# A change to a kernel

A Trainium2 kernel in raw Bass. Each change is traced through the code before it is run; then its result is given, and at the end why.

## The inputs

From the reference program:

~~~python
kernel_name = 'mk_prb_d2_jaxref_r8_3bb18f'
~~~

The reference program's inputs, by name, type and shape:

~~~text
L0_attn_x: float32 [8, 512, 128]
L0_attn_ddlerp_w: float32 [128, 128]
L0_attn_mix_r: float32 [128]
L0_attn_mix_k: float32 [128]
L0_attn_mix_v: float32 [128]
L0_attn_mix_g: float32 [128]
L0_attn_mix_w: float32 [128]
L0_attn_r_w: float32 [128, 128]
L0_attn_k_w: float32 [128, 128]
L0_attn_v_w: float32 [128, 128]
L0_attn_g_w: float32 [128, 128]
L0_attn_w_w: float32 [128, 128]
L0_attn_out_w: float32 [128, 128]
L0_attn_gn_weight: float32 [128]
L0_attn_gn_bias: float32 [128]
L0_ffn_w_qr: float32 [4, 128]
L0_ffn_w_kvr: float32 [4, 128]
L0_ffn_w_q: float32 [4, 512, 128]
L0_ffn_w_kv: float32 [4, 1024, 128]
L0_ffn_w_out: float32 [4, 128, 512]
L0_ffn_null_kv: float32 [2, 4, 8, 1, 64]
L0_ffn_null_token: float32 [1, 1, 128]
L1_attn_W_in: float32 [128, 136]
L1_attn_b_in: float32 [136]
L1_attn_W_g: float32 [136, 8]
L1_attn_b_g: float32 [8]
L1_attn_W_out: float32 [136, 128]
L1_attn_b_out: float32 [128]
L1_ffn_Wq: float32 [128, 2560]
L1_ffn_Wkv: float32 [128, 5120]
L1_ffn_Ws: float32 [128, 40]
L1_ffn_Wd: float32 [128, 40]
L1_ffn_Wo: float32 [64, 640]
~~~

## The kernel

This version passes the check below. Parts that the changes do not touch are left out, as marked.

~~~python
from contextlib import ExitStack
import concourse.bass as bass
from concourse import mybir
F32 = mybir.dt.float32
I32 = mybir.dt.int32
ALU = mybir.AluOpType
ACT = mybir.ActivationFunctionType
X = mybir.AxisListType.X
P = 128
B, T, D = 8, 512, 128
NT = T // P
LN_EPS = 1e-5
AH, ADH = 16, 8
GN_EPS = 0.00064
NPAIR = 4
G, NQ, NK = 4, 128, 64
H, DH = 8, 64
HP = H // 2
# ... lines 19 to 22 left out
E, TOPK = 5, 3
KINDS = 3
CW = H * DH
SCALE = DH ** -0.5
# ... lines 27 to 32 stand in the diff
        self.banks, self.filled_sem, self.freed = banks, filled, freed
        self.at = {name: n for n, (name, _) in enumerate(units)}
        self.reader = [reader for _, reader in units]
    def bank(self, name):
        return self.banks[self.at[name] % len(self.banks)]
    def filled(self, name):
        return self.filled_sem, self.at[name] + 1
    def _read(self, n):
        who = self.reader[n]
        return self.freed[who], sum(1 for r in self.reader[:n + 1] if r == who)
    def free_for(self, name):
        n = self.at[name] - len(self.banks)
        return self._read(n) if n >= 0 else None
    def free_sem(self, name):
        return self.freed[self.reader[self.at[name]]]
    def was_read(self, name):
        return self._read(self.at[name])
def chunk_kind(c):
    return c // (KINDS * E), c // E % KINDS, c % E
def l0_slots():
# ... lines 53 to 55 left out
    more = [[("kv", 1)], [("wsum", 0)], [("scan", 1)], [("prod", 1)], [("kv", 2)], [("wsum", 1)],
            [("scan", 2)], [("prod", 2)]]
# ... lines 58 to 64 stand in the diff
    for g in range(G):
        a.append([("vwe", g)] + more.get(4 * g, []))
        a.append([("o", g)] + ([("pt", g + 1)] if g + 1 < G else []) + more.get(4 * g + 1, []))
# ... lines 68 to 94 stand in the diff
    for s, w in zip(l1, weight):
        while k < len(l0) and k < done / total * len(l0) + 0.5:
# ... lines 97 to 103 left out
def layers(nc, x, ddw, mixes, projw, gnw, gnb, qkr, wqn, wkn, wvn, won, nkT, nvT, null_token,
           winT, winT8, wcat, wg, wg8, bin_, bin8, bg, wout, wout9, wqkv, wsd, wor, out):
    ctx = ExitStack()
    with ctx:
        def sb(name, shape, dt=F32):
            return ctx.enter_context(nc.sbuf_tensor(name, shape, dt))
# ... lines 110 to 116 stand in the diff
        r_d = nc.dram_tensor("r_scratch", (D, T), F32, kind="Internal").ap()
        ident = sb("ident", [P, P])
# ... lines 119 to 138 left out
        wor_s = sb("wor_s", [P, 3, D])
# ... lines 140 to 144 left out
        xTp = sb("xTp", [P, T + 1])
# ... lines 146 to 180 left out
        x1 = sb("x1", [P, NT, D])
# ... lines 182 to 185 left out
        wins = sb("wins", [P, NT * 2 * H * E])
        yg = sb("yg", [P, E * CW])
        qk = sb("qk", [P, 2, HP, T])
        vv = sb("vv", [P, NT, CW])
        pr = sb("pr", [P, 3, T])
        beat = pr[:, 1, 0:NT * 2 * H * (E - 1)]
        pt = sb("pt", [P, 2, NT, P])
        oo = sb("oo", [P, 2, CW])
        zT = sb("zT", [P, 3, P])
        nmax = sb("nmax", [P, NATT])
        den = sb("den", [P, NATT])
        rden = sb("rden", [P, NATT])
# ... lines 198 to 202 left out
        lw = sb("lw", [P, 4 * B])
        MAGIC = 0x5F3759DF
# ... lines 205 to 223 stand in the diff
        r_fill = ssem("r_fill"); r_act = ssem("r_act"); r_dve = ssem("r_dve")
        yT_fill = ssem("yT_fill"); yT_read = ssem("yT_read"); att_fill = ssem("att_fill")
# ... lines 226 to 230 left out
        sel_ready = ssem("sel_ready"); selT_ready = ssem("selT_ready")
        smt_done = ssem("smt_done"); sig_ready = ssem("sig_ready")
# ... lines 233 to 247 stand in the diff
        p_units += [(f"fold{k}", "act") for k in range(4 * G)]
        p_units += [("u", "act"), ("nvw", "act"), ("wf", "act"), ("ws9", "act"), ("wmisc", "dve")]
# ... lines 250 to 259 left out
        RB = Banks(bank[5:7], r_fill, {"act": r_act, "dve": r_dve}, r_units)
        NBK = bank[7]
# ... lines 262 to 284 stand in the diff
        stage["wv"] = vv[:, :, :].rearrange("p a b -> p (a b)").rearrange("p (g c f) -> p g c f", g=G, c=HP)
        stage["wo"] = yg[:, 0:2048].rearrange("p (g c f) -> p g c f", g=G, c=HP)
# ... lines 287 to 292 left out
        xt_ev = ax
# ... lines 294 to 341 left out
        def _(sp):
            sp.dma_start(qkr_s[:, :], qkr).then_inc(p_ldw, 16)
            for b in range(B):
                src, k = (xa, b) if b < 4 else (xb, b - 4)
# ... lines 346 to 360 left out
            for b in range(B):
                src, k = (xa, b) if b < 4 else (xb, b - 4)
                sp.wait_ge(p_xn, NT * (b + 1))
# ... lines 364 to 377 stand in the diff
                sp.sem_clear(range(lo_sem, hi_sem + 1))
                sp.sem_clear(it_end)
                sp.sem_inc(it_go, 1)
            next_step()
# ... lines 382 to 388 stand in the diff
                                 posT_d[one].rearrange("a p n -> (a p) n")).then_inc(ld_posT, 16)
# ... lines 390 to 398 stand in the diff
                                 two.unsqueeze(1).broadcast_to((AH, ADH, 2 * T))).then_inc(s[q % 2], 16)
                def l0_vre():
# ... lines 401 to 408 left out
                def l0_wsum(q):
                    if q + 2 < NPAIR:
                        sp.wait_ge(ot_done, q + 1)
# ... lines 412 to 433 stand in the diff
        def _(gp):
            gp.memset(ident[:, :], 0.0).then_inc(p_cst, 1)
# ... lines 436 to 445 left out
            gp.memset(dec[:, 0:1], 0.0).then_inc(p_cst, 1)
            gp.memset(st9[:, :], 1.0).then_inc(p_cst, 1)
# ... lines 448 to 454 stand in the diff
                    gp.wait_ge(*RB.was_read("k"))
                gp.wait_ge(vb_in[q % 2], 16 * (q // 2 + 1))
# ... lines 457 to 488 left out
            def l0_x1():
                gp.wait_ge(base_s, 2)
# ... lines 491 to 526 stand in the diff
                run(st, BODY)
# ... lines 528 to 530 left out
        def _(act):
            act.preload_act_table_set("exp_and_others")
# ... lines 533 to 539 stand in the diff
                act.wait_ge(*PB.filled(f"fold{k}"))
                g, which = k // 4, k % 4
                dst, scale = (A_s, SCALE) if which < 2 else (M_s, 1.0)
# ... lines 543 to 565 left out
            def l0_kwe():
                copy("k", RB, kf[:, :], RB.bank("k")[:, :])
                act.wait_ge(*RB.filled("w"))
                act.activation(dec[:, 1:T], RB.bank("w")[:, 1:T], ACT.Tanh, scale=0.5).then_inc(r_act, 1)
# ... lines 570 to 589 left out
                copy(f"o{g}", RB, ob[:, g, :], RB.bank(f"o{g}")[:, 0:D])
# ... lines 591 to 597 stand in the diff
                act.activation(sg[:, :], zg[:, :], ACT.Exp, scale=-1.0).then_inc(ex_s, 1)
                act.wait_ge(*YB.filled("gt"))
# ... lines 600 to 635 stand in the diff
                run(st, BODY)
# ... lines 637 to 639 left out
        def _(pe):
            def open_(banks, unit):
                f = banks.free_for(unit)
                if f is not None:
                    pe.wait_ge(*f)
                return banks.bank(unit)
# ... lines 646 to 651 left out
            for b in range(B):
                bk = open_(PB, f"xT{b}")
                pe.wait_ge(p_xn, NT * (b + 1))
                src, k = (xa, b) if b < 4 else (xb, b - 4)
# ... lines 656 to 694 left out
            for t in range(NT):
                mm = pe.transpose(LG[:, t * 64:(t + 1) * 64], cum[:, t * P:(t + 1) * P], ident[0:64, 0:64])
# ... lines 697 to 703 stand in the diff
                bk = open_(RB, "vrkw"[m])
# ... lines 705 to 795 left out
            def l0_scat():
# ... lines 797 to 799 left out
                for t in range(NT):
                    for g in range(G):
# ... lines 802 to 811 stand in the diff
                bk = open_(TB, "gates")
                pe.wait_ge(*TB.was_read("xT"))
# ... lines 814 to 819 left out
            def l1_chunk(n):
                if n < NCHUNK:
                    t, kind, e = chunk_kind(n)
# ... lines 823 to 895 stand in the diff
            with pe.Fori(0, B - 1) as i:
# ... lines 897 to 900 left out
        def _(dve):
# ... lines 902 to 906 left out
            for b in range(B):
                for k in range(2):
                    last = dve.tensor_copy(wr_pad[:, b, k * 32 + b * G:k * 32 + (b + 1) * G], qkr_s[:, k * G:(k + 1) * G])
            last.then_inc(p_blk, 1)
            dve.wait_ge(p_ldx, 16 * B)
            def batch(b):
                src, k = (xa, b) if b < 4 else (xb, b - 4)
                return src[:, k * T:(k + 1) * T]
            for b in range(B):
                for t in range(NT):
                    last = dve.bn_stats(stats[:, b * NT + t, :], batch(b)[:, t * D:(t + 1) * D])
# ... lines 918 to 989 left out
            def l0_kwe():
                dve.wait_ge(*RB.filled("k"))
                lerp(4)
# ... lines 993 to 1038 left out
            def l0_soft():
                dve.wait_ge(soft, 1)
                dve.wait_ge(*RB.was_read(f"s{G - 1}"))
# ... lines 1042 to 1047 stand in the diff
                   .then_inc(soft, 1)
            def l0_sums():
# ... lines 1050 to 1087 left out
            def l0_join():
# ... lines 1089 to 1091 left out
                dve.tensor_tensor(x3, RB.bank("scat")[:, :].rearrange("p (t d) -> p t d", t=NT),
                                  rcnt[:, :].unsqueeze(2).broadcast_to((P, NT, D)), ALU.mult).then_inc(r_dve, 1)
# ... lines 1094 to 1100 stand in the diff
                dve.wait_ge(ln_s, 1)
                for t in range(NT):
                    last = dve.bn_aggr(mv[:, t, :], stats[:, t, :])
                last.then_inc(ln_s, 1)
                dve.wait_ge(ln_s, 2)
                dve.tensor_scalar(lv[:, 0:NT], mv[:, 0:NT, 1], LN_EPS, None, ALU.add).then_inc(ln_s, 1)
                dve.wait_ge(ln_s, 3)
# ... lines 1108 to 1114 stand in the diff
            def l1_gates():
                dve.wait_ge(*TB.filled("gates"))
# ... lines 1117 to 1133 stand in the diff
                dve.tensor_scalar(sg[:, :], sg[:, :], 1.0, None, ALU.add).then_inc(rank_s, 1)
                dve.wait_ge(rank_s, n + 2)
# ... lines 1136 to 1138 left out
                m4 = wins[:, :].rearrange("p (t k n) -> p t k n", t=NT, k=2)
# ... lines 1140 to 1148 left out
                dve.scalar_tensor_tensor(out=inp, in0=YB.bank("si")[0:SD, :], scalar=bsi_s[:, 0:1], in1=inp,
                                         op0=ALU.add, op1=ALU.mult).then_inc(y_dve, 1)
                dve.wait_ge(sc_s, 2)
# ... lines 1152 to 1218 stand in the diff
            with dve.Fori(0, B - 1) as i:
                run(st, BODY)
                step_over(dve, i + 3)
            run(st, L1)
def kernel(**inputs):
# ... lines 1224 to 1258 left out
    for name, arr in laid.items():
        arr = np.ascontiguousarray(arr)
        arrays[f"in_{name}_dram"] = arr
        args.append(nc.dram_tensor(f"in_{name}_dram", arr.shape, _mybir.dt.from_np(arr.dtype), kind="ExternalInput").ap())
    args.append(nc.dram_tensor("out_0_dram", (B, T, D), F32, kind="ExternalOutput").ap())
# ... lines 1264 to 1266 left out
~~~

## The check

Each version is built for the chip and then run in the instruction-level simulator with its race detector on. The run must end, and the outputs must be finite and agree with the reference within bounds. A version can fail by a data race, a semaphore race, a deadlock, NaN or inf, wrong values, a read of memory that it has not written, or a refusal by the build. The simulator fills memory that was never written with NaN and refuses most reads of bytes that still belong to an earlier tile.

## Change 1, to the kernel above

~~~diff
--- before.py
+++ after.py
@@ -27,6 +27,12 @@
 NCHUNK = NT * KINDS * E
 NATT = NT * H
 Z_LO, Z_HI = -88.7, 16.6355
+G_LAG, Q_LAG, S_LAG, K_LAG = 1, 3, 2, 5
+PT_LAG, PV_LAG = 2, 3
+HALF = H // 2
+D_LAG = PV_LAG + H
+M_LAG = D_LAG + 1
+A_LAG, Z_LAG, F_LAG = D_LAG + 4, D_LAG + 5, D_LAG + 7
 N_LOADS = 18
 class Banks:
     def __init__(self, banks, filled, freed, units):
@@ -58,7 +64,8 @@
     for g in range(G):
         a.append([("axe", g)] + more[2 * g] + ([("se", g - 1)] if g else []))
         a.append([("s", g)] + ([("ax", g + 1)] if g + 1 < G else []) + more[2 * g + 1])
-    a += [[("se", G - 1), ("kv", 3)], [("soft",), ("wsum", 2), ("scan", 3)], [("exp",), ("prod", 3)],
+    a += [[("se", G - 1), ("kv", 3)], [("soft",), ("wsum", 2), ("scan", 3)], [("shift",), ("prod", 3)],
+          [("exp",)],
           [("sums",), ("wsum", 3)], [("norm",), ("gn1",)], [("ptn",), ("gnsq",)], [("ptne",), ("pt", 0), ("gn2",)],
           [("pte", 0), ("vw", 0)]]
     more = {0: [("gn3",)], 1: [("base",)], 4: [("yT",)], 5: [("yTe",)], 6: [("att",)]}
@@ -68,27 +75,21 @@
         a.append([("oe", g)] + ([("pte", g + 1)] if g + 1 < G else []) + more.get(4 * g + 2, []))
         if g + 1 < G:
             a.append([("vw", g + 1)] + more.get(4 * g + 3, []))
-    return a + [[("scat",)], [("join",)], [("x1",)]]
+    return a + [[("scat",)], [("join",)], [("x1",)], [("ln",)]]
 def l1_stages():
-    out = [("head",), ("gates",)]
-    out += [("chunk", c) for c in range(NCHUNK + 2)]
-    Z_LAG, F_LAG = 14, 15
-    for a in range(NATT + 2):
+    out = [("xT",), ("xTe",), ("gates",)] + [("rank", d) for d in range(1, E)] + [("sig",)]
+    out += [("chunk", c) for c in range(NCHUNK + K_LAG)]
+    for a in range(NATT - H + F_LAG + 1):
+        out += [("ze", t) for t in range(NT) if a == H * t + Z_LAG + 1]
         out.append(("att", a))
-        for t in range(NT - 1):
+        for t in range(NT):
             if a == H * t + Z_LAG:
                 out.append(("z", t))
             if a == H * t + F_LAG:
                 out.append(("fin", t))
-    for t in range(NT):
-        if H * t + Z_LAG > NATT + 1:
-            if ("z", t) not in out:
-                out.append(("z", t))
-        if ("fin", t) not in out and ("z", t) in out:
-            out.append(("fin", t))
     return out
 def spread(l1, l0):
-    cost = {"att": 1.8, "head": 3.0, "gates": 4.0, "fin": 1.0, "z": 1.0}
+    cost = {"att": 1.8, "gates": 2.0, "rank": 1.0, "sig": 2.0}
     out, k, done = [], 0, 0.0
     weight = [cost.get(s[0], 1.0) for s in l1]
     total = sum(weight)
@@ -110,7 +111,7 @@
         def sem(name):
             return ctx.enter_context(nc.semaphore(name))
         xn_d = nc.dram_tensor("xn_scratch", (B, P, NT * D), F32, kind="Internal").ap()
-        xT_d = nc.dram_tensor("xT_scratch", (B, P, T), F32, kind="Internal").ap()
+        xT_d = nc.dram_tensor("xT_scratch", (B + 1, P, T), F32, kind="Internal").ap()
         posT_d = nc.dram_tensor("posT_scratch", (B, P, NT * 2 * G), F32, kind="Internal").ap()
         pos_d = nc.dram_tensor("pos_scratch", (B, G * T), F32, kind="Internal").ap()
         v_d = nc.dram_tensor("v_scratch", (D, T), F32, kind="Internal").ap()
@@ -205,19 +206,19 @@
         bank = [ctx.enter_context(nc.psum_tensor(f"bank{k}", [P, 512], F32)) for k in range(8)]
         it_end = sem("it_end")
         it_go = sem("it_go")
+        out_sent = sem("out_sent")
         step_sems = []
         def ssem(name):
             s = sem(name)
             step_sems.append(s)
             return s
-        out_sent = ssem("out_sent")
         p_ld = ssem("p_ld"); p_ldx = ssem("p_ldx"); p_ldw = ssem("p_ldw"); p_cst = ssem("p_cst")
         p_bn = ssem("p_bn"); p_nt = ssem("p_nt"); p_xn = ssem("p_xn"); p_wr = ssem("p_wr")
         p_fill = ssem("p_fill"); p_act = ssem("p_act"); p_dve = ssem("p_dve")
         p_top = ssem("p_top"); p_pos = ssem("p_pos"); p_posT = ssem("p_posT"); p_zero = ssem("p_zero")
         p_blk = ssem("p_blk"); p_log = ssem("p_log"); p_st = [ssem(f"p_st{s}") for s in range(2)]; p_misc = ssem("p_misc")
         p_ld2 = ssem("p_ld2")
-        ld_x = ssem("ld_x"); ld_xn = ssem("ld_xn"); ld_xT = ssem("ld_xT")
+        ld_x = ssem("ld_x"); ld_xn = ssem("ld_xn"); x1_free = ssem("x1_free"); next_xT = ssem("next_xT")
         ld_posT = ssem("ld_posT"); ld_pos = ssem("ld_pos")
         dif_ready = ssem("dif_ready"); th_done = ssem("th_done"); e_done = ssem("e_done")
         af_ready = ssem("af_ready"); lerp_ready = ssem("lerp_ready")
@@ -233,15 +234,16 @@
         soft = ssem("soft"); e0_done = ssem("e0_done"); p0_ready = ssem("p0_ready")
         gn = ssem("gn"); sq_done = ssem("sq_done"); gnp = ssem("gnp"); y_ready = ssem("y_ready")
         cnt_s = ssem("cnt_s"); base_s = ssem("base_s"); join_s = ssem("join_s"); x1_new = ssem("x1_new")
-        x1_copied = ssem("x1_copied"); ln_s = ssem("ln_s"); xn2_ready = ssem("xn2_ready")
+        x1_copied = ssem("x1_copied"); ln_s = ssem("ln_s")
         t_fill = ssem("t_fill"); t_act = ssem("t_act"); t_dve = ssem("t_dve")
         y_fill = ssem("y_fill"); y_act = ssem("y_act"); y_dve = ssem("y_dve")
+        s_fill = ssem("s_fill"); s_act = ssem("s_act")
         o_dve = ssem("o_dve")
         ex_s = ssem("ex_s"); rank_s = ssem("rank_s"); gates_ready = ssem("gates_ready")
         sc_s = ssem("sc_s"); st_ready = ssem("st_ready")
-        v_add = ssem("v_add"); max_done = ssem("max_done"); rden_s = ssem("rden_s")
-        tr_part = ssem("tr_part"); z_read = ssem("z_read"); pv_done = ssem("pv_done")
-        zm_ready = ssem("zm_ready"); zt_done = ssem("zt_done"); fin_fill = ssem("fin_fill")
+        sum_add = ssem("sum_add"); max_done = ssem("max_done"); rden_s = ssem("rden_s")
+        tr_part = ssem("tr_part"); half_add = ssem("half_add"); pv_done = ssem("pv_done")
+        zm_ready = ssem("zm_ready"); zt_done = ssem("zt_done")
         lo_sem, hi_sem = step_sems[0].num, step_sems[-1].num
         assert [s.num for s in step_sems] == list(range(lo_sem, hi_sem + 1)), [s.num for s in step_sems]
         p_units = [(f"xT{b}", "act") for b in range(B)]
@@ -262,23 +264,32 @@
         t_units = [("xT", "act"), ("gates", "dve")]
         t_units += [(f"qk{u}", "act") for u in range(2 * NT)]
         for s in l1_stages():
-            if s[0] == "att" and 1 <= s[1] <= NATT:
-                t_units.append((f"pt{s[1] - 1}", "act" if s[1] % 2 else "dve"))
+            if s[0] == "att" and 0 <= s[1] - PT_LAG < NATT:
+                t_units.append((f"pt{s[1] - PT_LAG}", "act"))
             if s[0] == "z":
-                t_units.append((f"z{s[1]}", "fin"))
-        TB = Banks(bank[2:4], t_fill, {"act": t_act, "dve": t_dve, "fin": z_read}, t_units)
-        y_units = [("si", "dve"), ("gt", "act")]
-        y_units += [(f"y{c}", "dve") for c in range(NCHUNK)]
-        y_units += [(f"s{a}", "act") for a in range(NATT)]
-        YB = Banks(bank[0:2], y_fill, {"act": y_act, "dve": y_dve}, y_units)
-        OB = Banks(bank[4:5], pv_done, {"dve": o_dve}, [(f"o{t}", "dve") for t in range(NT)])
-        def qk_before(c):
-            return sum(1 for k in range(c) if chunk_kind(k)[1] < 2)
-        def v_before(c):
-            return sum(1 for k in range(c) if chunk_kind(k)[1] == 2)
-        def yg_slot(c):
-            s = qk_before(c) % 3 if chunk_kind(c)[1] < 2 else 3 + v_before(c) % 2
-            return yg[:, s * CW:(s + 1) * CW]
+                t_units.append((f"z{s[1]}", "act"))
+            if s[0] == "fin":
+                t_units.append((f"f{s[1]}", "dve"))
+        TB = Banks(bank[2:4], t_fill, {"act": t_act, "dve": t_dve}, t_units)
+        YB = Banks([bank[0], bank[1], bank[4]], y_fill, {"act": y_act, "dve": y_dve},
+                   [("si", "dve"), ("gt", "act")] + [(f"y{c}", "dve") for c in range(NCHUNK)])
+        SB = Banks(bank[0:2], s_fill, {"act": s_act}, [(f"s{a}", "act") for a in range(NATT)])
+        OBK = bank[4]
+        def q_before(c):
+            return sum(1 for k in range(c) if chunk_kind(k)[1] == 0)
+        def adds_before(c):
+            return sum(1 for k in range(c) if chunk_kind(k)[1] > 0 and chunk_kind(k)[2] > 0)
+        def gated(c):
+            t, kind, e = chunk_kind(c)
+            if kind == 0:
+                s = q_before(c) % 3
+                return yg[:, s * CW:(s + 1) * CW]
+            if e == 0:
+                return k_or_v_sum(t, kind)
+            s = adds_before(c) % 3
+            return pr[:, 2, :] if s == 2 else yg[:, (3 + s) * CW:(4 + s) * CW]
+        def k_or_v_sum(t, kind):
+            return oo[:, t % 2, :] if kind == 1 else vv[:, t, :]
         stage = {}
         stage["wq"] = qk[:, :, :, :].rearrange("p a b c -> p (a b c)")[:, 0:2048].rearrange("p (g c f) -> p g c f", g=G, c=HP)
         stage["wk"] = qk[:, :, :, :].rearrange("p a b c -> p (a b c)")[:, 2048:4096].rearrange("p (g c f) -> p g c f", g=G, c=HP)
@@ -364,14 +375,18 @@
                 sp.dma_start(xn_d[b], src[:, k * T:(k + 1) * T]).then_inc(p_wr, 16)
                 sp.wait_ge(p_act, PB.was_read(f"xT{b}")[1])
                 sp.dma_start(xT_d[b], xt_ev[:, b % 2, :]).then_inc(p_st[b % 2], 16)
+                if b == 0:
+                    sp.dma_start(xT_d[B], xt_ev[:, 0, :]).then_inc(p_st[0], 16)
             sp.wait_ge(p_pos, 1)
             sp.dma_start(pos_d.rearrange("b (g t) -> (b g) t", g=G), cum[0:B * G, :]).then_inc(p_wr, 16)
             sp.wait_ge(p_pos, 2)
             sp.dma_start(posT_d.rearrange("b p n -> p b n"),
                          posTb.rearrange("p b t k g -> p b (t k g)")).then_inc(p_wr, 16)
             sp.wait_ge(p_wr, 16 * (B + 2))
-            for s in p_st:
-                sp.wait_ge(s, 16 * B // 2)
+            sp.wait_ge(p_st[0], 16 * (B // 2 + 1))
+            sp.wait_ge(p_st[1], 16 * B // 2)
+            sp.dma_start(xTp[:, 1:T + 1], xT_d[0]).then_inc(next_xT, 16)
+            sp.wait_ge(next_xT, 16)
             sp.wait_ge(p_ld2, 16 * len(loads2))
             def next_step():
                 sp.wait_ge(it_end, 4)
@@ -382,7 +397,6 @@
             def stages_of(l0_b, l1_b):
                 def l0_load():
                     one = bass.ds(l0_b, 1)
-                    sp.dma_start(xTp[:, 1:T + 1], xT_d[one].rearrange("a p t -> (a p) t")).then_inc(ld_xT, 16)
                     sp.dma_start(xn[:, :, :].rearrange("p t d -> p (t d)"),
                                  xn_d[one].rearrange("a p t -> (a p) t")).then_inc(ld_xn, 16)
                     sp.dma_start(posT[:, :, :, :].rearrange("p t k g -> p (t k g)"),
@@ -390,9 +404,14 @@
                     sp.dma_start(selT[:, :, :].rearrange("p g t -> p (g t)"),
                                  pos_d[one].broadcast_to((P, G * T))).then_inc(ld_pos, 16)
                     if l1_b is not None:
+                        x1_frees()
                         sp.wait_ge(x1_copied, 1)
-                        sp.wait_ge(xn2_ready, NT)
                     sp.dma_start(xr[:, :, :], x[one].rearrange("a (t p) d -> p (a t) d", p=P)).then_inc(ld_x, 16)
+                def l0_kwe():
+                    sp.wait_ge(af_ready, 2)
+                    sp.wait_ge(dif_ready, 1)
+                    sp.wait_ge(*RB.filled("dd"))
+                    sp.dma_start(xTp[:, 1:T + 1], xT_d[bass.ds(l0_b + 1, 1)].rearrange("a p t -> (a p) t")).then_inc(next_xT, 16)
                 def pair(dst, src, q, s):
                     two = src.rearrange("(h q j) t -> q h (j t)", q=NPAIR, j=2)[q]
                     sp.dma_start(dst[:, q % 2, :, :].rearrange("p j t -> p (j t)"),
@@ -412,22 +431,29 @@
                         pair(vb, v_d, q + 2, vb_in)
                         pair(rb, r_d, q + 2, rb_in)
                 def l1_store():
-                    sp.wait_ge(*TB.was_read(f"z{NT - 1}"))
+                    sp.wait_ge(*TB.was_read(f"f{NT - 1}"))
                     sp.dma_start(out[bass.ds(l1_b, 1)].rearrange("a (t p) d -> p (a t) d", p=P),
                                  x1[:, :, :]).then_inc(out_sent, 16)
-                return l0_load, {("l0", "vre"): l0_vre, ("l0", "wsum"): l0_wsum}, l1_store
+                return l0_load, {("l0", "vre"): l0_vre, ("l0", "kwe"): l0_kwe, ("l0", "wsum"): l0_wsum}, l1_store
+            def x1_frees():
+                sp.wait_ge(out_sent, 16)
+                sp.sem_clear(out_sent)
+                sp.sem_inc(x1_free, 1)
             load, st, _ = stages_of(0, None)
             load()
             run(st, L0)
+            sp.wait_ge(next_xT, 16)
             next_step()
+            sp.sem_inc(out_sent, 16)
             with sp.Fori(0, B - 1) as i:
                 load, st, store = stages_of(i + 1, i)
                 load()
                 run(st, BODY)
                 store()
-                sp.wait_ge(out_sent, 16)
+                sp.wait_ge(next_xT, 16)
                 next_step()
             _, st, store = stages_of(None, B - 1)
+            x1_frees()
             store()
             sp.wait_ge(out_sent, 16)
         @block.gpsimd
@@ -448,7 +474,6 @@
             gp.memset(onesr, 1.0).then_inc(p_cst, 1)
             step_over(gp, 1)
             def l0_dd():
-                gp.wait_ge(ld_xT, 16)
                 gp.tensor_tensor(dif[:, :], xTp[:, 1:T + 1], xTp[:, 0:T], ALU.subtract).then_inc(dif_ready, 1)
             def l0_kv(q):
                 if q == 0:
@@ -491,36 +516,36 @@
                 gp.wait_ge(join_s, 1)
                 gp.tensor_tensor(xr[:, :, :].rearrange("p t d -> p (t d)"),
                                  xr[:, :, :].rearrange("p t d -> p (t d)"), xq[:, :], ALU.add).then_inc(x1_new, 1)
-            def l1_head():
+            def l1_xT():
+                gp.wait_ge(x1_free, 1)
                 gp.tensor_copy(x1[:, :, :], xr[:, :, :]).then_inc(x1_copied, 1)
             def l1_chunk(n):
-                c = n - 1
+                c = n - S_LAG
                 if not 0 <= c < NCHUNK:
                     return
                 t, kind, e = chunk_kind(c)
-                if kind == 2 and e > 0:
-                    m = v_before(c) - t - 1
+                if kind > 0 and e > 0:
                     gp.wait_ge(y_dve, YB.was_read(f"y{c}")[1])
-                    if m > 0:
-                        gp.wait_ge(v_add, m)
-                    gp.tensor_tensor(vv[:, t, :], vv[:, t, :], yg_slot(c), ALU.add).then_inc(v_add, 1)
+                    if e > 1:
+                        gp.wait_ge(sum_add, adds_before(c))
+                    dst = k_or_v_sum(t, kind)
+                    gp.tensor_tensor(dst, dst, gated(c), ALU.add).then_inc(sum_add, 1)
             def l1_att(a):
-                if a >= H + 1 and (a - H - 1) % H == 0:
-                    t = (a - H - 1) // H
-                    gp.wait_ge(*OB.was_read(f"o{t}"))
+                t, r = divmod(a - M_LAG, H)
+                if r == 0 and 0 <= t < NT:
+                    gp.wait_ge(o_dve, t + 1)
                     if t > 0:
                         gp.wait_ge(*TB.filled(f"z{t - 1}"))
-                    o4 = oo[:, t % 2, :].rearrange("p (h d) -> p h d", h=H)
-                    m4 = wins[:, :].rearrange("p (t k h e) -> p t k h e", t=NT, k=2, h=H)[:, t, 1, :, :]
                     for half in range(2):
-                        hs = slice(half * 4, half * 4 + 4)
+                        hs = slice(half * HALF, (half + 1) * HALF)
+                        m4 = wins[:, :].rearrange("p (t k h e) -> p t k h e", t=NT, k=2, h=H)[:, t, 1, hs, :]
                         gp.tensor_tensor(
                             yg[:, :].rearrange("p (h e d) -> p h e d", h=H, e=E)[:, hs],
-                            o4[:, hs].unsqueeze(2).broadcast_to((P, 4, E, DH)),
-                            m4[:, hs].unsqueeze(3).broadcast_to((P, 4, E, DH)), ALU.mult).then_inc(zm_ready, 1)
+                            oo[:, t % 2, :].rearrange("p (h d) -> p h d", h=H)[:, hs].unsqueeze(2).broadcast_to((P, HALF, E, DH)),
+                            m4.unsqueeze(3).broadcast_to((P, HALF, E, DH)), ALU.mult).then_inc(zm_ready, 1)
             st = {("l0", "dd"): l0_dd, ("l0", "kv"): l0_kv, ("l0", "prod"): l0_prod, ("l0", "norm"): l0_norm,
                   ("l0", "gnsq"): l0_gnsq, ("l0", "gn3"): l0_gn3, ("l0", "base"): l0_base, ("l0", "x1"): l0_x1,
-                  ("l1", "head"): l1_head, ("l1", "chunk"): l1_chunk, ("l1", "att"): l1_att}
+                  ("l1", "xT"): l1_xT, ("l1", "chunk"): l1_chunk, ("l1", "att"): l1_att}
             run(st, L0)
             step_over(gp, 2)
             with gp.Fori(0, B - 1) as i:
@@ -533,7 +558,7 @@
             for b in range(B):
                 act.wait_ge(*PB.filled(f"xT{b}"))
                 if b >= 2:
-                    act.wait_ge(p_st[b % 2], 16 * (b // 2))
+                    act.wait_ge(p_st[b % 2], 16 * (b // 2 + (b % 2 == 0)))
                     act.wait_ge(p_log, b - 1)
                 act.activation(xt_ev[:, b % 2, :], PB.bank(f"xT{b}")[:, :], ACT.Copy).then_inc(p_act, 1)
             for k in range(4 * G):
@@ -591,7 +616,7 @@
             def l0_yTe():
                 act.wait_ge(yT_fill, 1)
                 act.activation(lp[:, 1, :], NBK[:, :], ACT.Copy).then_inc(yT_read, 1)
-            def l1_head():
+            def l1_xTe():
                 copy("xT", TB, x2T[:, :], TB.bank("xT")[:, :])
             def l1_gates():
                 act.wait_ge(*TB.was_read("gates"))
@@ -600,36 +625,36 @@
                 act.activation(xn2[0:SD, :, :].rearrange("p a b -> p (a b)"), YB.bank("gt")[0:SD, :], ACT.Tanh,
                                bias=bgt_s[:, 0:1], scale=0.5).then_inc(y_act, 1)
             def l1_chunk(n):
-                c = n - 2
-                if 0 <= c < NCHUNK:
-                    t, kind, e = chunk_kind(c)
-                    if kind < 2 and e == E - 1:
+                for kind, lag in enumerate((Q_LAG, K_LAG)):
+                    c = n - lag
+                    if 0 <= c < NCHUNK and chunk_kind(c)[1:] == (kind, E - 1):
+                        t = chunk_kind(c)[0]
                         copy(f"qk{2 * t + kind}", TB, qk[:, kind, :, t * P:(t + 1) * P],
                              TB.bank(f"qk{2 * t + kind}")[:, :].rearrange("p (c n) -> p c n", c=HP))
             def l1_att(a):
                 if a < NATT:
                     act.wait_ge(max_done, a + 1)
+                    if a == 2:
+                        act.wait_ge(sum_add, adds_before(NCHUNK))
                     if a >= 3:
                         act.wait_ge(*TB.filled(f"pt{a - 3}"))
-                    act.activation(pr[:, a % 3, :], YB.bank(f"s{a}")[:, :], ACT.Exp, bias=nmax[:, a:a + 1],
-                                   accum_out=den[:, a:a + 1]).then_inc(y_act, 1)
-                n = a - 1
-                if 0 <= n < NATT and TB.reader[TB.at[f"pt{n}"]] == "act":
+                    act.activation(pr[:, a % 3, :], SB.bank(f"s{a}")[:, :], ACT.Exp, bias=nmax[:, a:a + 1],
+                                   accum_out=den[:, a:a + 1]).then_inc(s_act, 1)
+                n = a - PT_LAG
+                if 0 <= n < NATT:
                     if n >= 2:
                         act.wait_ge(pv_done, n - 1)
                     copy(f"pt{n}", TB, pt[:, n % 2, :, :].rearrange("p a b -> p (a b)"), TB.bank(f"pt{n}")[:, :])
-            def l1_z(t):
+            def l1_ze(t):
                 act.wait_ge(*TB.filled(f"z{t}"))
-                if t > 0:
-                    act.wait_ge(fin_fill, t)
                 act.activation(zT[:, 0:2, :].rearrange("p a b -> p (a b)"), TB.bank(f"z{t}")[:, 0:2 * P],
                                ACT.Copy).then_inc(zt_done, 1)
-                act.activation(zT[0:DH, 2, :], TB.bank(f"z{t}")[0:DH, 2 * P:3 * P], ACT.Copy).then_inc(zt_done, 1)
+                act.activation(zT[0:DH, 2, :], TB.bank(f"z{t}")[0:DH, 2 * P:3 * P], ACT.Copy).then_inc(t_act, 1)
             st = {("l0", "tanh"): l0_tanh, ("l0", "vre"): l0_vre, ("l0", "kwe"): l0_kwe, ("l0", "ge"): l0_ge,
                   ("l0", "gqe"): l0_gqe, ("l0", "gke"): l0_gke, ("l0", "smalle"): l0_smalle, ("l0", "axe"): l0_axe,
                   ("l0", "exp"): l0_exp, ("l0", "ptne"): l0_ptne, ("l0", "pte"): l0_pte, ("l0", "oe"): l0_oe,
-                  ("l0", "yTe"): l0_yTe, ("l1", "head"): l1_head, ("l1", "gates"): l1_gates,
-                  ("l1", "chunk"): l1_chunk, ("l1", "att"): l1_att, ("l1", "z"): l1_z}
+                  ("l0", "yTe"): l0_yTe, ("l1", "xTe"): l1_xTe, ("l1", "gates"): l1_gates,
+                  ("l1", "chunk"): l1_chunk, ("l1", "att"): l1_att, ("l1", "ze"): l1_ze}
             run(st, L0)
             step_over(act, 2)
             with act.Fori(0, B - 1) as i:
@@ -697,7 +722,6 @@
             mm.then_inc(p_posT, 1)
             step_over(pe, 1)
             def l0_dd():
-                pe.wait_ge(ld_xT, 16)
                 bk = open_(RB, "dd")
                 pe.matmul(bk[:, :], ddw_s[:, :], xTp[:, 0:T], start=True, stop=True).then_inc(r_fill, 1)
             def project(m):
@@ -802,10 +826,9 @@
                         mm = pe.matmul(bk[:, t * P:(t + 1) * P], selT[:, g, t * P:(t + 1) * P], ob[:, g, :],
                                        start=(g == 0), stop=(g == G - 1))
                 mm.then_inc(r_fill, 1)
-            def l1_head():
+            def l1_xT():
                 bk = open_(TB, "xT")
                 for t in range(NT):
-                    pe.wait_ge(xn2_ready, t + 1)
                     mm = pe.transpose(bk[:, t * P:(t + 1) * P], xn2[:, t, :], ident[:, :])
                 mm.then_inc(t_fill, 1)
             def l1_gates():
@@ -823,73 +846,82 @@
                     bk = open_(YB, f"y{n}")
                     pe.matmul(bk[:, :], x2T[:, t * P:(t + 1) * P], wqkv_s[:, kind, e, :], start=True, stop=True)\
                       .then_inc(y_fill, 1)
-                c = n - 2
-                if 0 <= c < NCHUNK:
-                    t, kind, e = chunk_kind(c)
-                    if kind < 2:
-                        u = f"qk{2 * t + kind}"
-                        bk = open_(TB, u) if e == 0 else TB.bank(u)
-                        pe.wait_ge(y_dve, YB.was_read(f"y{c}")[1])
-                        src = yg_slot(c)
-                        for p_ in range(HP):
-                            mm = pe.matmul(bk[:, p_ * P:(p_ + 1) * P], src[:, p_ * P:(p_ + 1) * P], ident[:, :],
-                                           is_transpose=True, start=(e == 0 and p_ == 0), stop=(e == E - 1),
-                                           skip_group_check=True)
-                        mm.then_inc(t_fill if e == E - 1 else tr_part, 1)
+                c = n - Q_LAG
+                if 0 <= c < NCHUNK and chunk_kind(c)[1] == 0:
+                    t, _, e = chunk_kind(c)
+                    u = f"qk{2 * t}"
+                    bk = open_(TB, u) if e == 0 else TB.bank(u)
+                    pe.wait_ge(y_dve, YB.was_read(f"y{c}")[1])
+                    src = gated(c)
+                    for p_ in range(HP):
+                        mm = pe.matmul(bk[:, p_ * P:(p_ + 1) * P], src[:, p_ * P:(p_ + 1) * P], ident[:, :],
+                                       is_transpose=True, start=(e == 0 and p_ == 0), stop=(e == E - 1),
+                                       skip_group_check=True)
+                    mm.then_inc(t_fill if e == E - 1 else tr_part, 1)
+                c = n - K_LAG
+                if 0 <= c < NCHUNK and chunk_kind(c)[1:] == (1, E - 1):
+                    t = chunk_kind(c)[0]
+                    bk = open_(TB, f"qk{2 * t + 1}")
+                    pe.wait_ge(sum_add, adds_before(c + 1))
+                    for p_ in range(HP):
+                        mm = pe.transpose(bk[:, p_ * P:(p_ + 1) * P], k_or_v_sum(t, 1)[:, p_ * P:(p_ + 1) * P], ident[:, :])
+                    mm.then_inc(t_fill, 1)
             def l1_att(a):
                 if a < NATT:
                     t, h = a // H, a % H
                     hs = slice((h % 2) * DH, (h % 2) * DH + DH)
-                    bk = open_(YB, f"s{a}")
+                    bk = open_(SB, f"s{a}")
                     if a == 0:
                         pe.wait_ge(*TB.was_read(f"qk{2 * NT - 1}"))
+                        pe.wait_ge(*YB.was_read(f"y{NCHUNK - 1}"))
                     pe.matmul(bk[:, :], qk[hs, 0, h // 2, t * P:(t + 1) * P], qk[hs, 1, h // 2, :], start=True, stop=True)\
-                      .then_inc(y_fill, 1)
-                n = a - 1
+                      .then_inc(s_fill, 1)
+                n = a - PT_LAG
                 if 0 <= n < NATT:
                     bk = open_(TB, f"pt{n}")
-                    pe.wait_ge(*YB.was_read(f"s{n}"))
+                    pe.wait_ge(*SB.was_read(f"s{n}"))
                     for c in range(NT):
                         mm = pe.transpose(bk[:, c * P:(c + 1) * P], pr[:, n % 3, c * P:(c + 1) * P], ident[:, :])
                     mm.then_inc(t_fill, 1)
-                n = a - 2
+                n = a - PV_LAG
                 if 0 <= n < NATT:
                     t, h = n // H, n % H
-                    bk = open_(OB, f"o{t}") if h == 0 else OB.bank(f"o{t}")
                     if n == 0:
-                        pe.wait_ge(v_add, NT * (E - 1))
+                        pe.wait_ge(sum_add, adds_before(NCHUNK))
+                    if t > 0 and h == 0:
+                        pe.wait_ge(o_dve, t)
                     pe.wait_ge(*TB.was_read(f"pt{n}"))
                     for c in range(NT):
-                        mm = pe.matmul(bk[:, h * DH:(h + 1) * DH], pt[:, n % 2, c, :], vv[:, c, h * DH:(h + 1) * DH],
+                        mm = pe.matmul(OBK[:, h * DH:(h + 1) * DH], pt[:, n % 2, c, :], vv[:, c, h * DH:(h + 1) * DH],
                                        start=(c == 0), stop=(c == NT - 1))
                     mm.then_inc(pv_done, 1)
             def l1_z(t):
                 bk = open_(TB, f"z{t}")
-                for h in range(H):
-                    if h % 4 == 0:
-                        pe.wait_ge(zm_ready, 2 * t + h // 4 + 1)
+                pe.wait_ge(half_add, t + 1)
+                for h in range(HALF):
                     for c in range(3):
                         w = min(P, E * DH - c * P)
                         k = h * E * DH + c * P
                         mm = pe.matmul(bk[0:w, c * P:(c + 1) * P], yg[:, k:k + w], ident[:, :], is_transpose=True,
-                                       start=(h == 0 and c == 0), stop=(h == H - 1), skip_group_check=True)
+                                       start=(h == 0 and c == 0), stop=(h == HALF - 1), skip_group_check=True)
                 mm.then_inc(t_fill, 1)
             def l1_fin(t):
-                bk = TB.bank(f"z{t}")[:, 3 * P:4 * P]
-                pe.wait_ge(zt_done, 2 * t + 2)
+                bk = open_(TB, f"f{t}")[:, 0:D]
                 ts = slice(t * P, (t + 1) * P)
                 if t == 0:
                     pe.wait_ge(st_ready, 1)
                 pe.matmul(bk, x2T[:, ts], wfold_s[:, :], start=True, stop=False)
                 pe.matmul(bk, st9[:, ts], ws9_s[:, :], start=False, stop=False)
+                pe.wait_ge(zt_done, t + 1)
+                pe.wait_ge(*TB.was_read(f"z{t}"))
                 pe.matmul(bk, zT[:, 0, :], wor_s[:, 0, :], start=False, stop=False)
                 pe.matmul(bk, zT[:, 1, :], wor_s[:, 1, :], start=False, stop=False)
-                pe.matmul(bk, zT[0:DH, 2, :], wor_s[0:DH, 2, :], start=False, stop=True).then_inc(fin_fill, 1)
+                pe.matmul(bk, zT[0:DH, 2, :], wor_s[0:DH, 2, :], start=False, stop=True).then_inc(t_fill, 1)
             st = {("l0", "dd"): l0_dd, ("l0", "vr"): l0_vr, ("l0", "kw"): l0_kw, ("l0", "g"): l0_g, ("l0", "gq"): l0_gq,
                   ("l0", "gk"): l0_gk, ("l0", "small"): l0_small, ("l0", "ax"): l0_ax, ("l0", "s"): l0_s,
                   ("l0", "wsum"): l0_wsum, ("l0", "yT"): l0_yT, ("l0", "att"): l0_att, ("l0", "ptn"): l0_ptn,
                   ("l0", "pt"): l0_pt, ("l0", "vw"): l0_vw, ("l0", "o"): l0_o, ("l0", "scat"): l0_scat,
-                  ("l1", "head"): l1_head, ("l1", "gates"): l1_gates, ("l1", "chunk"): l1_chunk,
+                  ("l1", "xT"): l1_xT, ("l1", "gates"): l1_gates, ("l1", "chunk"): l1_chunk,
                   ("l1", "att"): l1_att, ("l1", "z"): l1_z, ("l1", "fin"): l1_fin}
             run(st, L0)
             step_over(pe, 2)
@@ -1042,6 +1074,7 @@
                 dve.tensor_reduce(hmax[:, :], skeys, X, ALU.max).then_inc(soft, 1)
                 dve.wait_ge(soft, 2)
                 dve.tensor_tensor(hmax[:, :], hmax[:, :], snull, ALU.max).then_inc(soft, 1)
+            def l0_shift():
                 dve.wait_ge(soft, 3)
                 dve.tensor_tensor(snull, snull, hmax[:, :], ALU.subtract).then_inc(soft, 1)
                 dve.tensor_tensor(skeys, skeys, hmax[:, :].unsqueeze(2).broadcast_to((P, G * H, NK)), ALU.subtract)\
@@ -1094,7 +1127,8 @@
                 dve.wait_ge(*RB.was_read("scat"))
                 dve.wait_ge(att_fill, 1)
                 dve.tensor_tensor(xq[:, :], xq[:, :], NBK[:, :], ALU.add).then_inc(join_s, 1)
-            def l1_head():
+            def l0_ln():
+                dve.wait_ge(x1_new, 1)
                 for t in range(NT):
                     last = dve.bn_stats(stats[:, t, :], xr[:, t, :])
                 last.then_inc(ln_s, 1)
@@ -1108,7 +1142,7 @@
                 newton(dve, ly, lv, lw, NT, ln_s, 3)
                 for t in range(NT):
                     dve.tensor_scalar(xn2[:, t, :], xr[:, t, :], mv[:, t, 0:1], ly[:, t:t + 1],
-                                      ALU.subtract, ALU.mult).then_inc(xn2_ready, 1)
+                                      ALU.subtract, ALU.mult)
             NG = NT * 2 * H
             z3 = zg[:, :].rearrange("p (n e) -> p n e", e=E)
             w3 = wins[:, :].rearrange("p (n e) -> p n e", e=E)
@@ -1117,17 +1151,18 @@
                 dve.tensor_scalar(zg[:, :], TB.bank("gates")[:, 0:NG * E], Z_HI, Z_LO, ALU.min, ALU.max).then_inc(t_dve, 1)
                 dve.tensor_copy(w3, rank0[:, :].unsqueeze(1).broadcast_to((P, NG, E))).then_inc(rank_s, 1)
                 dve.wait_ge(*TB.was_read("gates"))
-                n = 1
-                for d in range(1, E):
-                    b3 = beat[:, 0:NG * (E - d)].rearrange("p (n e) -> p n e", e=E - d)
-                    if d > 1:
-                        dve.wait_ge(rank_s, n)
-                    dve.tensor_tensor(b3, z3[:, :, 0:E - d], z3[:, :, d:E], ALU.is_ge).then_inc(rank_s, 1)
-                    dve.wait_ge(rank_s, n + 1)
-                    dve.tensor_tensor(w3[:, :, 0:E - d], w3[:, :, 0:E - d], b3, ALU.add).then_inc(rank_s, 1)
-                    dve.wait_ge(rank_s, n + 2)
-                    dve.tensor_tensor(w3[:, :, d:E], w3[:, :, d:E], b3, ALU.subtract).then_inc(rank_s, 1)
-                    n += 3
+            def l1_rank(d):
+                n = 1 + 3 * (d - 1)
+                b3 = beat[:, 0:NG * (E - d)].rearrange("p (n e) -> p n e", e=E - d)
+                if d > 1:
+                    dve.wait_ge(rank_s, n)
+                dve.tensor_tensor(b3, z3[:, :, 0:E - d], z3[:, :, d:E], ALU.is_ge).then_inc(rank_s, 1)
+                dve.wait_ge(rank_s, n + 1)
+                dve.tensor_tensor(w3[:, :, 0:E - d], w3[:, :, 0:E - d], b3, ALU.add).then_inc(rank_s, 1)
+                dve.wait_ge(rank_s, n + 2)
+                dve.tensor_tensor(w3[:, :, d:E], w3[:, :, d:E], b3, ALU.subtract).then_inc(rank_s, 1)
+            def l1_sig():
+                n = 1 + 3 * (E - 1)
                 dve.wait_ge(rank_s, n)
                 dve.tensor_scalar(wins[:, :], wins[:, :], E - TOPK - 0.5, None, ALU.is_gt).then_inc(rank_s, 1)
                 dve.wait_ge(ex_s, 1)
@@ -1152,67 +1187,64 @@
                 dve.wait_ge(*YB.was_read("si"))
                 dve.tensor_tensor_scan(st9[0:SD, :], gate, inp, 0.0, ALU.mult, ALU.add).then_inc(st_ready, 1)
                 dve.wait_ge(gates_ready, 2)
+                dve.wait_ge(st_ready, 1)
             g5 = sg[:, :].rearrange("p (t k h e) -> p t k h e", t=NT, k=2, h=H)
             def l1_chunk(n):
-                c = n - 1
+                c = n - G_LAG
                 if not 0 <= c < NCHUNK:
                     return
                 t, kind, e = chunk_kind(c)
-                dst = vv[:, t, :] if kind == 2 and e == 0 else yg_slot(c)
-                if kind < 2:
-                    old = [k for k in range(c) if chunk_kind(k)[1] < 2]
+                if kind == 0:
+                    old = [k for k in range(c) if chunk_kind(k)[1] == 0]
                     if len(old) >= 3:
-                        o = old[-3]
-                        ot, ok, oe = chunk_kind(o)
+                        ot, _, oe = chunk_kind(old[-3])
                         if oe == E - 1:
-                            dve.wait_ge(*TB.filled(f"qk{2 * ot + ok}"))
+                            dve.wait_ge(*TB.filled(f"qk{2 * ot}"))
                         else:
                             dve.wait_ge(tr_part, sum(1 for k in old[:-2] if chunk_kind(k)[2] < E - 1))
-                elif e > 0:
-                    same = [k for k in range(c) if chunk_kind(k)[1] == 2 and chunk_kind(k)[2] > 0
-                            and v_before(k) % 2 == v_before(c) % 2]
-                    if same:
-                        dve.wait_ge(v_add, sum(1 for k in range(same[-1] + 1)
-                                               if chunk_kind(k)[1] == 2 and chunk_kind(k)[2] > 0))
+                elif e == 0:
+                    if kind == 1 and t >= 2:
+                        dve.wait_ge(*TB.filled(f"qk{2 * (t - 2) + 1}"))
+                elif adds_before(c) >= 3:
+                    dve.wait_ge(sum_add, adds_before(c) - 2)
                 dve.wait_ge(*YB.filled(f"y{c}"))
-                dve.tensor_tensor(dst.rearrange("p (h d) -> p h d", h=H),
+                dve.tensor_tensor(gated(c).rearrange("p (h d) -> p h d", h=H),
                                   YB.bank(f"y{c}")[:, :].rearrange("p (h d) -> p h d", h=H),
                                   g5[:, t, 1 if kind == 0 else 0, :, e].unsqueeze(2).broadcast_to((P, H, DH)),
                                   ALU.mult).then_inc(y_dve, 1)
             def l1_att(a):
-                if a < NATT:
-                    dve.wait_ge(*YB.filled(f"s{a}"))
-                    dve.tensor_reduce(nmax[:, a:a + 1], YB.bank(f"s{a}")[:, :], X, ALU.max, negate=True)\
-                       .then_inc(max_done, 1)
-                n = a - 1
-                if 0 <= n < NATT and TB.reader[TB.at[f"pt{n}"]] == "dve":
-                    if n >= 2:
-                        dve.wait_ge(pv_done, n - 1)
-                    dve.wait_ge(*TB.filled(f"pt{n}"))
-                    dve.tensor_copy(pt[:, n % 2, :, :].rearrange("p a b -> p (a b)"), TB.bank(f"pt{n}")[:, :])\
-                       .then_inc(t_dve, 1)
-                if a >= H + 1 and (a - H - 1) % H == 0:
-                    t = (a - H - 1) // H
+                t, r = divmod(a - D_LAG, H)
+                if r == 0 and 0 <= t < NT:
                     hs = slice(t * H, (t + 1) * H)
-                    dve.wait_ge(*YB.was_read(f"s{H * t + H - 1}"))
+                    dve.wait_ge(*SB.was_read(f"s{H * t + H - 1}"))
                     dve.reciprocal(rden[:, hs], den[:, hs]).then_inc(rden_s, 1)
                     dve.wait_ge(rden_s, t + 1)
                     if t >= 2:
                         dve.wait_ge(zm_ready, 2 * (t - 1))
                     dve.wait_ge(pv_done, H * (t + 1))
                     dve.tensor_tensor(oo[:, t % 2, :].rearrange("p (h d) -> p h d", h=H),
-                                      OB.bank(f"o{t}")[:, :].rearrange("p (h d) -> p h d", h=H),
+                                      OBK[:, :].rearrange("p (h d) -> p h d", h=H),
                                       rden[:, hs].unsqueeze(2).broadcast_to((P, H, DH)), ALU.mult).then_inc(o_dve, 1)
+                if a < NATT:
+                    dve.wait_ge(*SB.filled(f"s{a}"))
+                    dve.tensor_reduce(nmax[:, a:a + 1], SB.bank(f"s{a}")[:, :], X, ALU.max, negate=True)\
+                       .then_inc(max_done, 1)
+                t, r = divmod(a - A_LAG, H)
+                if r == 0 and 0 <= t < NT:
+                    n = HALF * E * DH
+                    dve.wait_ge(zm_ready, 2 * t + 2)
+                    dve.tensor_tensor(yg[:, 0:n], yg[:, 0:n], yg[:, n:2 * n], ALU.add).then_inc(half_add, 1)
             def l1_fin(t):
-                dve.wait_ge(fin_fill, t + 1)
+                dve.wait_ge(*TB.filled(f"f{t}"))
                 if t == 0:
                     dve.wait_ge(x1_copied, 1)
-                dve.tensor_tensor(x1[:, t, :], x1[:, t, :], TB.bank(f"z{t}")[:, 3 * P:4 * P], ALU.add).then_inc(z_read, 1)
+                dve.tensor_tensor(x1[:, t, :], x1[:, t, :], TB.bank(f"f{t}")[:, 0:D], ALU.add).then_inc(t_dve, 1)
             st = {("l0", "lerp"): l0_lerp, ("l0", "vre"): l0_vre, ("l0", "kwe"): l0_kwe, ("l0", "ge"): l0_ge,
                   ("l0", "selq"): l0_selq, ("l0", "gqe"): l0_gqe, ("l0", "gke"): l0_gke, ("l0", "scan"): l0_scan,
                   ("l0", "smalle"): l0_smalle, ("l0", "se"): l0_se, ("l0", "soft"): l0_soft, ("l0", "sums"): l0_sums,
                   ("l0", "vwe"): l0_vwe, ("l0", "gn1"): l0_gn1, ("l0", "gn2"): l0_gn2, ("l0", "join"): l0_join,
-                  ("l1", "head"): l1_head, ("l1", "gates"): l1_gates, ("l1", "chunk"): l1_chunk,
+                  ("l0", "shift"): l0_shift, ("l0", "ln"): l0_ln,
+                  ("l1", "gates"): l1_gates, ("l1", "rank"): l1_rank, ("l1", "sig"): l1_sig, ("l1", "chunk"): l1_chunk,
                   ("l1", "att"): l1_att, ("l1", "fin"): l1_fin}
             run(st, L0)
             step_over(dve, 2)
~~~

### Trace

1. Hunks in order.
   - Lag constants are added. `l0_slots` gains `shift` and a final `ln`. `l1_stages` is rebuilt as xT, xTe, gates, rank 1-4, sig, chunks 0..64 and att 0..42, with ze/z/fin.
   - `xT_d` grows to B+1. `out_sent` leaves `step_sems`. New semaphores: `x1_free`, `next_xT`, `s_fill`, `s_act`, `sum_add`, `half_add`.
   - TB gains `f{t}`. YB takes banks 0, 1, 4. SB takes banks 0-1. OBK is bank 4.
   - Gated slots become yg 0-2 for q, and yg 3-4 plus `pr[:, 2]` for adds. K sums live in `oo`, V sums in `vv`.
   - SP duplicates xT_d[0] into xT_d[8], preloads xTp, prefetches the next xT in kwe, and lets the output store run into the next step.
   - gp does K and V adds. ACT copies every pt and z. PE transposes K once per tile, halves the z transposes, and puts fin in its own bank. DVE splits soft and gates, moves LN into L0, and adds the two yg halves.

2. Prologue counts. Even slots now see DMAs for b=0,0,2,4,6, which is 80 = `16 * (B // 2 + 1)`. ACT at b=2 waits 16*(1+1)=32, both b=0 stores; at b=3 it waits 16, at b=4 it waits 48. Each target is the full sum issued so far, so partial completions cannot meet it early.

3. xT prefetch range. Step i loads `bass.ds(l0_b + 1, 1)` with l0_b=i+1, so the top is 8, inside the nine rows, and row 8 was written. SP waits `next_xT` 16 before every `next_step()`, so PE and gp may drop `ld_xT`.

4. Can the prefetch overwrite xTp too early? dd on gp is covered by `dif_ready`, dd on PE by `RB.filled("dd")`. Other xTp readers would be in the lerp code, behind `af_ready` 2. Those lines are left out, so this closes only as far as the wait names show. Staging aliases of xTp in the prologue are also unseen.

5. `out_sent` and x1. SP incs 16 once before the loop. Each load waits 16, clears and incs `x1_free`; gp `l1_xT` waits `x1_free` before overwriting x1. The loop's store raises it to 16 again, and the final `x1_frees()` consumes that. Clear follows wait on SP, with no store in flight. `next_step` clears lo_sem..hi_sem, and `out_sent` was created before them. SP then waits `x1_copied`, which gp supplies early in BODY, before reloading xr.

6. LN move. `l0_ln` waits `x1_new` 1, counts ln_s 1, 2, 3, then writes xn2 with no increment. The next reader is PE `l1_xT` one step later, behind `step_over`, whose body is left out. The old code handed gp's x1 result to DVE's LN over the same boundary. Within BODY, xn2's older readers precede: PE through the gates fill, and the scan through the new `dve.wait_ge(st_ready, 1)`.

7. Rank counts. gates gives 1; d=1 gives 2, 3, 4; d=2 waits 4; sig starts at 1+12=13, and is_gt makes 14. The sg add makes 15, which `n + 2` waits for. `soft` 3 is likewise waited in shift.

8. YB rotation. si is bank 0, gt 1, y0 4, y1 0. PE at n opens y{n}, freeing y{n-3}, which DVE read at stage n-2. y2 frees gt through `y_act` 1. Before s0, PE waits for y59's read, so banks 0, 1 and 4 are free for SB and OBK.

9. Q slots. c=3 reuses c=0's slot and waits `tr_part` 1, which PE gives at n=3 while DVE needs it at n=4. For c=17, old[-3] is c=4 (e=4), so it waits for qk0's fill. Only q transposes increment `tr_part` now, matching the sum.

10. Add slots. Add m waits `sum_add` m-2, so add m-3 is finished. K t=2 reuses oo[0] after `TB.filled("qk1")`. gp with e>1 waits all its prior adds; e=1 sees DVE's e=0 write through `y_dve`. For t=0 the K transpose c=9 at n=14 waits adds_before(10)=4; gp added c=9 at n=11. Total adds are 4*2*4=32. ACT waits that before exp writes `pr[:, 2]`, and PE waits it before PV. `beat` lies in pr[:, 1], apart from the third slot.

11. TB order. q0 opens at n=3 and fills at n=7, k0 at n=14, q1 opens at n=18, in unit order. In attention the order is pt14, z0 (a=16), pt15 (17), pt16, f0 (18). ACT reads pt14 at 16, z0 in ze at 17 before pt15, so `t_act` counts follow the units. pt16 frees z0, read in stage 17; pt18 at a=20 frees f0, read by DVE at 18.

12. Could the attention tail form a cycle? For t=0: PV head 7 is at PE a=10; DVE's divide at a=11 waits `pv_done` 8; gp at 12 waits `o_dve` 1. DVE's half add at 15 waits `zm_ready` 2, PE's z at 16 waits `half_add` 1, ze is at 17 and fin at 18. For t=3: divide 35, gp 36, add 39, z 40, ze 41, fin 42, and range(43) reaches 42. Each wait points to an earlier stage or to an earlier producer within its stage.

13. Buffer reuse there. PV of t=1 waits `o_dve` 1 before overwriting OBK. gp's yg for t waits z{t-1}'s fill. zT for t+1 is written after z{t+1} is filled, later on PE than f{t}; the Trainium skill's tensor-engine page has MATMULs completing in program order. pt slot n waits `pv_done` n-1, and pr slot a waits for pt{a-3}.

14. Values. Half add: 4*5*64=1280, and yg is 2560 wide, so head h is added to h+4. Four transposed accumulations then finish the sum of eight heads. Widths per head are 128, 128, 64, matching zT and wor_s. One start at h=0, c=0 clears the bits for the bank; later column ranges overwrite first and then add, the rule in the skill's PSUM page. fin's five matmuls form one uninterrupted group in its own bank.

15. In L1, gp touches only SBUF: yg, oo, vv, pr, wins, x1, xr. The DVE half add has both inputs starting at partition 0. SBUF does not grow, and semaphores grow by one net.

16. Store: `TB.was_read("f3")` is `t_dve` 5, gates plus four fins, covering all of x1.

17. No printed fault is found. The riskiest new access is the xTp prefetch during a step; its visible closure is `af_ready` 2, `dif_ready` 1 and the dd fill, with the lerp lines unseen. A data race there would be the likeliest failure. The forecast is a pass.

Verdict before the run: it passes the check (chance of passing: 77 in 100).

### Result

The version passed the check.

## Why change 1 passed

A near version failed with a data race:

~~~text
PsumBankConflict: PSUM bank conflict (core 0): DVE READ(bank4) and the earlier PE WRITE(bank4) both use PSUM bank 4, partitions 0-31, and nothing orders them: the earlier instruction is PE instruction #628 and engine DVE is only synchronized with PE instructions through #620.
Prior Instruction I-2090 :  PE Matmult out=[dt.float32@bank4_set+256:[[512, 128], [1, 64]]] in=[dt.float32@vv_set+1792:[[2048, 128], [1, 64]], dt.float32@pt_set+384:[[1024, 128], [1, 128]]] start_tensor_calc=False stop_tensor_calc=True tile_size=(128, 128) tile_position=(0, 0)  update:S[pv_done]++1
[cut]
~~~

From that version to this one (the hunks that bear on the fault; 2 others are left out):

~~~diff
--- before.py
+++ after.py
@@ -31,7 +31,7 @@
 PT_LAG, PV_LAG = 2, 3
 HALF = H // 2
-D_LAG = (PV_LAG + HALF, PV_LAG + H)
-M_LAG = (PV_LAG + HALF + 1, PV_LAG + H + 1)
-A_LAG, Z_LAG, F_LAG = 14, 15, 17
+D_LAG = PV_LAG + H
+M_LAG = D_LAG + 1
+A_LAG, Z_LAG, F_LAG = D_LAG + 4, D_LAG + 5, D_LAG + 7
 N_LOADS = 18
 class Banks:
@@ -890,6 +889,6 @@
                     if n == 0:
                         pe.wait_ge(sum_add, adds_before(NCHUNK))
-                    if t > 0 and h % HALF == 0:
-                        pe.wait_ge(o_dve, 2 * (t - 1) + h // HALF + 1)
+                    if t > 0 and h == 0:
+                        pe.wait_ge(o_dve, t)
                     pe.wait_ge(*TB.was_read(f"pt{n}"))
                     for c in range(NT):
@@ -1215,23 +1214,20 @@
                                   ALU.mult).then_inc(y_dve, 1)
             def l1_att(a):
+                t, r = divmod(a - D_LAG, H)
+                if r == 0 and 0 <= t < NT:
+                    hs = slice(t * H, (t + 1) * H)
+                    dve.wait_ge(*SB.was_read(f"s{H * t + H - 1}"))
+                    dve.reciprocal(rden[:, hs], den[:, hs]).then_inc(rden_s, 1)
+                    dve.wait_ge(rden_s, t + 1)
+                    if t >= 2:
+                        dve.wait_ge(zm_ready, 2 * (t - 1))
+                    dve.wait_ge(pv_done, H * (t + 1))
+                    dve.tensor_tensor(oo[:, t % 2, :].rearrange("p (h d) -> p h d", h=H),
+                                      OBK[:, :].rearrange("p (h d) -> p h d", h=H),
+                                      rden[:, hs].unsqueeze(2).broadcast_to((P, H, DH)), ALU.mult).then_inc(o_dve, 1)
                 if a < NATT:
                     dve.wait_ge(*SB.filled(f"s{a}"))
                     dve.tensor_reduce(nmax[:, a:a + 1], SB.bank(f"s{a}")[:, :], X, ALU.max, negate=True)\
                        .then_inc(max_done, 1)
-                for half in range(2):
-                    t, r = divmod(a - D_LAG[half], H)
-                    if r == 0 and 0 <= t < NT:
-                        first, last = H * t + half * HALF, H * t + (half + 1) * HALF
-                        dve.wait_ge(*SB.was_read(f"s{last - 1}"))
-                        dve.reciprocal(rden[:, first:last], den[:, first:last]).then_inc(rden_s, 1)
-                        dve.wait_ge(rden_s, 2 * t + half + 1)
-                        if t >= 2:
-                            dve.wait_ge(zm_ready, 2 * (t - 2) + half + 1)
-                        dve.wait_ge(pv_done, last)
-                        cols = slice(half * HALF * DH, (half + 1) * HALF * DH)
-                        dve.tensor_tensor(oo[:, t % 2, cols].rearrange("p (h d) -> p h d", h=HALF),
-                                          OBK[:, cols].rearrange("p (h d) -> p h d", h=HALF),
-                                          rden[:, first:last].unsqueeze(2).broadcast_to((P, HALF, DH)), ALU.mult)\
-                           .then_inc(o_dve, 1)
                 t, r = divmod(a - A_LAG, H)
                 if r == 0 and 0 <= t < NT:
~~~

The easiest place to break was bank 4 (`OBK`), where PE accumulates eight heads of a query tile side by side and DVE then reads them. DVE reads only after `dve.wait_ge(pv_done, H * (t + 1))`, that is 8, 16, 24, 32, so every PV matmul of the tile is complete. PE opens the next tile only after `if t > 0 and h == 0:` / `pe.wait_ge(o_dve, t)`. The bank thus passes whole between the engines.

The near version waited `dve.wait_ge(pv_done, last)` with `last` at a half tile and read `OBK[:, cols]`, while PE had no wait on that read before heads 4 to 7. Its message shows this: the PE write at bank4+256 is 64 wide, so it is column 4*64, head 4; vv+1792 is 3*512+256, the last key block of that head. DVE was synchronized only through #620, the write was #628. The DVE read's columns are not printed; likely it is the first half, columns 0 to 255. Disjoint columns do not help. The skill's PSUM page gives the rule by bank and 32-partition quadrant, reads and writes alike, and the checker's message applies the same rule. `D_LAG` now places the divide after all eight heads in stage order, but the waits, not the lag, give the order.

The trace in hindsight. Steps 12 and 13 decided it: the divide "waits `pv_done` 8", and "PV of t=1 waits `o_dve` 1 before overwriting OBK". Together these give both directions of the bank 4 handover, though the trace did not say that the wait must cover a whole bank rather than the columns read. Step 17 called the xTp prefetch the riskiest access; steps 4 and 6 rested on left-out lines (other xTp readers, staging aliases, the body of `step_over`). The simulator's pass settles those doubts for this run only; a run on a chip is not run.

To carry over. When an evacuation of a PSUM accumulator is split or moved against the matmuls filling it, check that the reader's wait covers every write into that bank and quadrant up to the next handover, not only the columns it reads, and that the next write waits for the read.
